# A change to a kernel

A Trainium2 kernel in raw Bass for eight cores. Each change is traced through the code before it is run; then its result is given, and at the end why.

## The inputs

From the reference program:

~~~python
kernel_name = 'mk_adj_resnorm_d1_adj_r2_4d41e1'
_drawn_inputs = setup_inputs
def setup_inputs(seed: int=0):
    np.random.seed(seed)
    _w = jnp.asarray
    def _rec_inputs():
        import jax
        import jax.numpy as jnp
        _gk = jax.random.key(seed)
        x = -0.003407 + 1.001 * jax.random.normal(jax.random.fold_in(_gk, 1), (64, 128, 64), jnp.float32)
        _w = (1.0 + jnp.arange(128, dtype=jnp.float32)) ** (-0.5)
        _w = _w / _w.mean()
        _pij = jnp.clip(0.125 * _w[:, None] * _w[None, :], 0.0, 1.0)
        _a = jax.random.uniform(jax.random.fold_in(_gk, 2), (64, 128, 128)) < _pij
        _a = jnp.logical_or(_a, jnp.swapaxes(_a, -1, -2))
        _a = jnp.logical_or(_a, jnp.eye(128, dtype=bool))
        _af = _a.astype(jnp.float32)
        _af = _af * jax.random.uniform(jax.random.fold_in(_gk, 3), (64, 128, 128), jnp.float32, 0.05, 0.999994)
        adj = _af
        return (x, adj)
    x, adj = _rec_inputs()
    def _L0_gnn_setup():
        import jax, jax.numpy as jnp
        import numpy as np
        B, N, F_IN, H = (4, 256, 64, 128)
        key = jax.random.key(seed)
        ks = jax.random.split(key, 14)
        s = lambda fan_in: 1.0 / np.sqrt(fan_in)
        inp = {'x': jax.random.normal(ks[0], (B, N, F_IN), dtype=jnp.float32), 'adj': jax.random.uniform(ks[1], (B, N, N), dtype=jnp.float32), 'skip_conn': 0, 'W_e1': jax.random.uniform(ks[2], (2 * F_IN, H), minval=-s(2 * F_IN), maxval=s(2 * F_IN)), 'b_e1': jax.random.uniform(ks[3], (H,), minval=-s(2 * F_IN), maxval=s(2 * F_IN)), 'W_e2': jax.random.uniform(ks[4], (H, H), minval=-s(H), maxval=s(H)), 'b_e2': jax.random.uniform(ks[5], (H,), minval=-s(H), maxval=s(H)), 'W_n1': jax.random.uniform(ks[6], (H, H), minval=-s(H), maxval=s(H)), 'b_n1': jax.random.uniform(ks[7], (H,), minval=-s(H), maxval=s(H)), 'W_n2': jax.random.uniform(ks[8], (H, H), minval=-s(H), maxval=s(H)), 'b_n2': jax.random.uniform(ks[9], (H,), minval=-s(H), maxval=s(H)), 'W_out': jax.random.uniform(ks[10], (F_IN + H, F_IN), minval=-s(F_IN + H), maxval=s(F_IN + H)), 'b_out': jax.random.uniform(ks[11], (F_IN + H,), minval=-s(F_IN + H), maxval=s(F_IN + H))[:F_IN]}
        return inp
    _L0_gnn_all = _L0_gnn_setup()
    _L0_gnn_in = {k: v for k, v in _L0_gnn_all.items() if k in ('W_e1', 'b_e1', 'W_e2', 'b_e2', 'W_n1', 'b_n1', 'W_n2', 'b_n2', 'W_out', 'b_out')}
    del _L0_gnn_all
    return {'x': x, 'adj': adj, 'L0_gnn_W_e1': _L0_gnn_in['W_e1'], 'L0_gnn_b_e1': _L0_gnn_in['b_e1'], 'L0_gnn_W_e2': _L0_gnn_in['W_e2'], 'L0_gnn_b_e2': _L0_gnn_in['b_e2'], 'L0_gnn_W_n1': _L0_gnn_in['W_n1'], 'L0_gnn_b_n1': _L0_gnn_in['b_n1'], 'L0_gnn_W_n2': _L0_gnn_in['W_n2'], 'L0_gnn_b_n2': _L0_gnn_in['b_n2'], 'L0_gnn_W_out': _L0_gnn_in['W_out'], 'L0_gnn_b_out': _L0_gnn_in['b_out']}
def setup_inputs(seed=0):
    import zlib
    import numpy as np
    out = dict(_drawn_inputs(seed))
    spreads = {}
    factors = {'L0_gnn_b_e1': 4.353, 'L0_gnn_b_n1': 8.0, 'L0_gnn_b_n2': 3.846}
    for name, (base, spread) in spreads.items():
        noise = np.random.default_rng([zlib.crc32(name.encode()), seed]).standard_normal(out[name].shape)
        drawn = base * np.exp(spread * noise) if base else spread * noise
        out[name] = jnp.asarray(drawn.astype(out[name].dtype))
    for name, factor in factors.items():
        out[name] = (out[name] * factor).astype(out[name].dtype)
    return out
~~~

## The kernel

This version passes the check below.

~~~python
from contextlib import ExitStack
import concourse.bass as bass
from concourse import mybir
ALU = mybir.AluOpType
ACT = mybir.ActivationFunctionType
F32 = mybir.dt.float32
BF16 = mybir.dt.bfloat16
CORES = 8
TJ = 8
BANK = 512
Z_RING = 3
Y_RING = 5
P_RING = 3
A_RING = 6
CHUNK = 4
FIRST_TILES = 8
WIDE = (1, 3, 5, 7, 9, 11, 13)
LAST_WIDE = (1, 3, 5, 7, 9, 11, 13)
DIRECT = ()
FIRST_Y = 3
WARM_UP = 4
DMA = 16
LN_EPS = 1e-5
GROUPS = ((0, 1), (2, 3), (4, 5), (6,), (7,))
PARTS = ((1, 5), (5, 8))
PE_EARLY = (6, 9, 16, 18, 24)
ACT_EARLY = ((0, 3), (0, 4), (1, 0), (1, 1), (1, 5))
PE_NODE = (4, 7, 10)
ACT_BIAS, ACT_PREP, ACT_NODE, ACT_ROOT = (0, 6), (1, 2), (2, 4), 5
DVE_NORM = (26, 27, 28, 29, 30)
def build_gnn(nc, x_ones, adj_t, adj_n, adj_first, pack, edge_pack, node_pack, out_pack, out):
    K, B, N = x_ones.shape
    F = K - 1
    H = edge_pack.shape[0]
    TILES = N // TJ
    PAIRS = TILES // 2
    ALL = TILES * B
    CHUNKS = ALL // CHUNK
    HALF = BANK // N
    assert N == 128 and H == 128 and TJ == 2 * HALF and CHUNK == 4 and TILES % CHUNK == 0
    assert sum(GROUPS, ()) == tuple(range(B)) and all(len(g) <= 2 for g in GROUPS)
    with ExitStack() as ctx:
        def sb(name, shape, dt=F32):
            return ctx.enter_context(nc.sbuf_tensor(name, shape, dt))
        def ps(name, shape):
            return ctx.enter_context(nc.psum_tensor(name, shape, F32))
        def sem(name):
            return ctx.enter_context(nc.semaphore(name))
        first_pack = sb("first_pack", [K, 2 * H + N])
        w_v, w_u = first_pack[:, 0:H], first_pack[:, H:2 * H]
        first_x = first_pack[:, 2 * H:2 * H + N]
        edge_sb = sb("edge_sb", [H, H + 1])
        w_e2, b_e2 = edge_sb[:, 0:H], edge_sb[:, H:H + 1]
        node_sb = sb("node_sb", [H, 2 * H + F + 2])
        w_n1, w_n2 = node_sb[:, 0:H], node_sb[:, H:2 * H]
        w_out_h = node_sb[:, 2 * H:2 * H + F]
        b_n1, b_n2 = node_sb[:, 2 * H + F:2 * H + F + 1], node_sb[:, 2 * H + F + 1:2 * H + F + 2]
        out_sb = sb("out_sb", [K, 2 * F])
        w_out_x, eye = out_sb[:, 0:F], out_sb[:, F:2 * F]
        neg_b_e2 = sb("neg_b_e2", [H, 1])
        mean_x = sb("mean_x", [K, 1])
        mean_h = sb("mean_h", [H, 1])
        spare_x = sb("spare_x", [K, F])
        spare_h = sb("spare_h", [H, F])
        x_sb = sb("x_sb", [K, B, N])
        adj_nat = sb("adj_nat", [N, B, N])
        adj_wide = sb("adj_wide", [H, A_RING, CHUNK, TJ, N])
        first_vu = sb("first_vu", [H, 2, N])
        v = sb("v", [H, B, N])
        u = sb("u", [H, B, N])
        b_wide = sb("b_wide", [H, N])
        b_rows = sb("b_rows", [N, H])
        agg = sb("agg", [H, B, N])
        y_ring = sb("y_ring", [H, Y_RING, 2 * TJ, N])
        prod = sb("prod", [H, P_RING, TJ, N])
        node1 = sb("node1", [H, 2 * N])
        node2 = sb("node2", [H, 2 * N])
        squares = sb("squares", [N, 2, F])
        total = sb("total", [N, 2])
        var4 = sb("var4", [N, 2])
        inv2 = sb("inv2", [N, 2])
        std = sb("std", [N, 2])
        rstd = sb("rstd", [N, 2])
        quarter_eps = sb("quarter_eps", [N, 1])
        y_out = sb("y_out", [N, 2, 2, F])
        root_in = sb("root_in", [N, 1])
        zeros = sb("zeros", [H, BANK], BF16)
        z_ps = ps("z_ps", [H, Z_RING, TJ, N])
        act_bank = ps("act_bank", [H, BANK])
        first_ps = act_bank[:, 0:2 * N]
        wide_sums = act_bank[:, 2 * N:4 * N].rearrange("p (s n) -> p s n", s=2)
        node_bank = ps("node_bank", [H, BANK])
        node_ps = node_bank[:, 0:2 * N]
        dev_ps = node_bank[:, 2 * N:2 * N + 2 * F]
        std2 = node_bank[:, 2 * N + 2 * F:2 * N + 2 * F + 2]
        first_pack_in = sem("first_pack_in")
        edge_pack_in = sem("edge_pack_in")
        node_pack_in = sem("node_pack_in")
        out_pack_in = sem("out_pack_in")
        x_in = sem("x_in")
        adj_nat_in = sem("adj_nat_in")
        neg_b_set = sem("neg_b_set")
        root_in_set = sem("root_in_set")
        zeros_set = sem("zeros_set")
        eps_set = sem("eps_set")
        tile_in = [sem(f"tile_in_{t}") for t in range(FIRST_TILES)]
        half_in = [sem(f"half_in_{k}") for k in range(2 * A_RING - FIRST_TILES // 2)]
        adj_in = [sem(f"adj_in_{s}") for s in range(A_RING)]
        vu_done = sem("vu_done")
        first_saved = sem("first_saved")
        early_mm = sem("early_mm")
        early_saved = sem("early_saved")
        b_wide_set = sem("b_wide_set")
        first_y_dve = sem("first_y_dve")
        first_y_act = sem("first_y_act")
        y_sum = sem("y_sum")
        y_ready = sem("y_ready")
        z_ready = sem("z_ready")
        z_free = sem("z_free")
        wide_summed = sem("wide_summed")
        wide_saved = sem("wide_saved")
        eye_added = sem("eye_added")
        means_done = sem("means_done")
        out_weights_set = sem("out_weights_set")
        node_mm = sem("node_mm")
        node_act = sem("node_act")
        squared = sem("squared")
        root_done = sem("root_done")
        norm_step = sem("norm_step")
        stored = [sem(f"stored_{s}") for s in range(2)]
        NORM = len(DVE_NORM)
        LAST = len(GROUPS) - 1
        ends = {group[-1] + 1: g for g, group in enumerate(GROUPS)}
        def wide(tile):
            return tile % TILES in (LAST_WIDE if tile // TILES == B - 1 else WIDE)
        def direct(pair):
            return pair > 2 and pair % PAIRS in DIRECT
        def relus(pair):
            return sum(not direct(n) for n in range(1, pair + 1))
        def wides(tile):
            return sum(wide(n) for n in range(tile + 1))
        def freed(tile, half):
            before = sum(1 if wide(n) else 2 for n in range(tile))
            return before + (1 if wide(tile) else half + 1)
        def vu_saves(b):
            return 0 if b == 0 else 2 if b < PARTS[1][0] else 4
        def v_of(b):
            return v[:, b, :] if b else first_vu[:, 0, :]
        def u_of(b):
            return u[:, b, :] if b else first_vu[:, 1, :]
        def flat(a):
            return a.rearrange("p b n -> p (b n)")
        block = ctx.enter_context(nc.Block())
        @block.sync
        def _(sp):
            def first_tile(t):
                dst = adj_wide[:, t // CHUNK, t % CHUNK].rearrange("p j i -> p (j i)")
                sp.dma_start(dst, adj_first[t]).then_inc(tile_in[t], DMA)
            def first_half(k):
                t = FIRST_TILES + 2 * k
                src = adj_t[t // TILES, t % TILES * TJ:(t % TILES + 2) * TJ, :].rearrange("j i -> (j i)")
                dst = adj_wide[:, t // CHUNK, t % CHUNK:t % CHUNK + 2].rearrange("p t j i -> p (t j i)")
                sp.dma_start(dst, src.partition_broadcast(H)).then_inc(half_in[k], DMA)
            def adj_chunk(c):
                sp.wait_ge(z_free, freed((c - A_RING) * CHUNK + CHUNK - 1, 1))
                b, q = divmod(c, TILES // CHUNK)
                src = adj_t[b, q * CHUNK * TJ:(q + 1) * CHUNK * TJ, :].rearrange("j i -> (j i)")
                sp.dma_start(adj_wide[:, c % A_RING].rearrange("p t j i -> p (t j i)"),
                             src.partition_broadcast(H)).then_inc(adj_in[c % A_RING], DMA)
            def store(g):
                first, size = GROUPS[g][0], len(GROUPS[g])
                sp.wait_ge(norm_step, NORM * (g + 1))
                sp.dma_start(out[first:first + size].rearrange("b n f -> n b f"), y_out[:, g % 2, 0:size, :]
                             ).then_inc(stored[g % 2], DMA)
            sp.dma_start(first_pack[:], pack).then_inc(first_pack_in, DMA)
            for t in range(5):
                first_tile(t)
            sp.dma_start(x_sb[:], x_ones).then_inc(x_in, DMA)
            for t in range(5, FIRST_TILES):
                first_tile(t)
            for k in range(len(half_in)):
                first_half(k)
                if k == 1:
                    sp.dma_start(node_sb[:], node_pack).then_inc(node_pack_in, DMA)
                    sp.dma_start(out_sb[:], out_pack).then_inc(out_pack_in, DMA)
                if k == 3:
                    sp.dma_start(adj_nat[:], adj_n).then_inc(adj_nat_in, DMA)
            for c in range(A_RING, CHUNKS):
                adj_chunk(c)
                if c == 19:
                    store(0)
                if c == 27:
                    store(1)
            for g in range(2, LAST + 1):
                store(g)
            sp.wait_ge(stored[0], DMA * (LAST // 2 + 1))
            sp.wait_ge(stored[1], DMA * ((LAST + 1) // 2))
        @block.gpsimd
        def _(pool):
            for pair in range(FIRST_Y // 2, PAIRS * B):
                b, p = divmod(pair, PAIRS)
                if pair == FIRST_Y // 2:
                    pool.wait_ge(first_saved, 1)
                if b and p == 0:
                    pool.wait_ge(early_saved, vu_saves(b))
                if pair >= Y_RING:
                    pool.wait_ge(z_ready, 4 * (pair - Y_RING + 1))
                lo, at = max(0, FIRST_Y - 2 * pair) * TJ, p * 2 * TJ
                y = y_ring[:, pair % Y_RING, lo:, :]
                shape = [H, 2 * TJ - lo, N]
                if direct(pair):
                    for n in range(2 * TJ):
                        ins = nc.gpsimd.tensor_scalar(y[:, n, :], v_of(b), u_of(b)[:, at + n:at + n + 1], 0.0,
                                                      ALU.add, ALU.max)
                    ins.then_inc(y_sum, 1)
                else:
                    each_v = v_of(b).unsqueeze(1).broadcast_to(shape)
                    each_u = u_of(b)[:, at + lo:at + 2 * TJ].unsqueeze(2).broadcast_to(shape)
                    nc.gpsimd.tensor_tensor(y, each_v, each_u, ALU.add).then_inc(y_sum, 1)
                if pair == PAIRS + 1:
                    pool.wait_ge(out_pack_in, DMA)
                    nc.gpsimd.tensor_tensor(w_out_x, w_out_x, eye, ALU.add).then_inc(eye_added, 1)
        @block.scalar
        def _(act):
            act.dma_start(edge_sb[:], edge_pack).then_inc(edge_pack_in, DMA)
            act.wait_ge(root_in_set, 1)
            nc.scalar.activation(root_in[:], root_in[:], ACT.Sqrt)
            def first_y(tile):
                for n in range(TJ):
                    j = tile * TJ + n
                    ins = nc.scalar.activation(y_ring[:, tile // 2, tile % 2 * TJ + n, :], first_vu[:, 0, :],
                                               ACT.Relu, bias=first_vu[:, 1, j:j + 1])
                    if n % HALF == HALF - 1:
                        ins.then_inc(first_y_act, 1)
            def save_early(k):
                act.wait_ge(early_mm, k + 1)
                if k == 4:
                    nc.scalar.activation(b_rows[:], node_bank[:, 0:H], ACT.Copy).then_inc(early_saved, 1)
                    return
                lo, hi = PARTS[k // 2]
                dst = flat((u if k % 2 else v)[:, lo:hi])
                nc.scalar.activation(dst, node_bank[:, 0:(hi - lo) * N], ACT.Copy).then_inc(early_saved, 1)
            def relu_y(pair):
                act.wait_ge(y_sum, pair + 1 - FIRST_Y // 2)
                slot = y_ring[:, pair % Y_RING, max(0, FIRST_Y - 2 * pair) * TJ:, :]
                nc.scalar.activation(slot, slot, ACT.Relu).then_inc(y_ready, 1)
            def sum_wide(tile):
                b, t = divmod(tile, TILES)
                act.wait_ge(z_free, freed(tile, 1))
                for n in range(TJ):
                    p = prod[:, (wides(tile) - 1) % P_RING, n, :]
                    if b == B - 1:
                        to = agg[:, b, t * TJ + n:t * TJ + n + 1]
                    else:
                        to = wide_sums[:, b % 2, t * TJ + n:t * TJ + n + 1]
                    ins = nc.scalar.activation(p, p, ACT.Copy, accum_out=to)
                ins.then_inc(wide_summed, 1)
            def save_wide(b):
                act.wait_ge(wide_summed, wides(TILES * (b + 1) - 1))
                step, count = WIDE[1] - WIDE[0], len(WIDE)
                assert WIDE == tuple(range(WIDE[0], WIDE[-1] + 1, step))
                pieces = [a.rearrange("p (t n) -> p t n", n=TJ)[:, WIDE[0]:WIDE[-1] + 1:step, :]
                          for a in (agg[:, b, :], wide_sums[:, b % 2, :])]
                nc.scalar.activation(pieces[0], pieces[1], ACT.Copy).then_inc(wide_saved, 1)
            def spread_bias():
                act.wait_ge(zeros_set, 1)
                act.wait_ge(edge_pack_in, DMA)
                nc.scalar.activation(b_wide[:], zeros[:, 0:N], ACT.Identity, bias=b_e2).then_inc(b_wide_set, 1)
            def prepare():
                act.wait_ge(node_pack_in, DMA)
                nc.scalar.activation(spare_h[:], w_out_h, ACT.Copy, scale=-1.0 / F, accum_out=mean_h[:]
                                     ).then_inc(means_done, 1)
                act.wait_ge(eye_added, 1)
                nc.scalar.activation(spare_x[:], w_out_x, ACT.Copy, scale=-1.0 / F, accum_out=mean_x[:]
                                     ).then_inc(means_done, 1)
                act.wait_ge(means_done, 2)
                nc.scalar.activation(w_out_h, w_out_h, ACT.Identity, bias=mean_h[:]).then_inc(out_weights_set, 1)
                nc.scalar.activation(w_out_x, w_out_x, ACT.Identity, bias=mean_x[:]).then_inc(out_weights_set, 1)
            def node_relu(g, layer):
                dst, bias = ((node1, b_n1), (node2, b_n2))[layer]
                cols = len(GROUPS[g]) * N
                act.wait_ge(node_mm, 3 * g + layer + 1)
                nc.scalar.activation(dst[:, 0:cols], node_ps[:, 0:cols], ACT.Relu, bias=bias
                                     ).then_inc(node_act, 1)
            def root(g):
                size = len(GROUPS[g])
                act.wait_ge(node_mm, 3 * g + 3)
                if g:
                    act.wait_ge(norm_step, NORM * g)
                for k in range(size):
                    ins = nc.scalar.activation(squares[:, k, :], dev_ps[:, k * F:(k + 1) * F], ACT.Square,
                                               accum_out=total[:, k:k + 1])
                ins.then_inc(squared, 1)
                act.wait_ge(squared, g + 1)
                act.wait_ge(eps_set, 1)
                nc.scalar.activation(std2[:, 0:size], total[:, 0:size], ACT.Sqrt, bias=quarter_eps[:],
                                     scale=0.25 / F).then_inc(root_done, 1)
            act.wait_ge(vu_done, 1)
            nc.scalar.activation(first_vu[:].rearrange("p s n -> p (s n)"), first_ps, ACT.Copy
                                 ).then_inc(first_saved, 1)
            act.wait_ge(first_saved, 1)
            for tile in range(1, FIRST_Y):
                first_y(tile)
            relu_y(FIRST_Y // 2)
            for b in range(B):
                for p in range(PAIRS):
                    pair = PAIRS * b + p
                    if pair + 2 < PAIRS * B and not direct(pair + 2):
                        relu_y(pair + 2)
                    if b and p == 0:
                        save_wide(b - 1)
                    if b in ends and p in ACT_NODE:
                        node_relu(ends[b], ACT_NODE.index(p))
                    if b in ends and p == ACT_ROOT:
                        root(ends[b])
                    if (b, p) in ACT_EARLY:
                        save_early(ACT_EARLY.index((b, p)))
                    if (b, p) == ACT_BIAS:
                        spread_bias()
                    if (b, p) == ACT_PREP:
                        prepare()
                    for tile in (2 * pair, 2 * pair + 1):
                        if wide(tile):
                            sum_wide(tile)
            node_relu(LAST, 0)
            node_relu(LAST, 1)
            root(LAST)
        @block.vector
        def _(dve):
            nc.vector.memset(root_in[:], 1.0).then_inc(root_in_set, 1)
            nc.vector.memset(zeros[:], 0.0).then_inc(zeros_set, 1)
            nc.vector.memset(quarter_eps[:], 0.25 * LN_EPS).then_inc(eps_set, 1)
            dve.wait_ge(first_saved, 1)
            for n in range(TJ):
                ins = nc.vector.tensor_scalar(y_ring[:, 0, n, :], first_ps[:, 0:N], first_vu[:, 1, n:n + 1], 0.0,
                                              ALU.add, ALU.max)
                if n % HALF == HALF - 1:
                    ins.then_inc(first_y_dve, 1)
            dve.wait_ge(edge_pack_in, DMA)
            nc.vector.tensor_scalar(neg_b_e2[:], b_e2, -1.0, None, ALU.mult).then_inc(neg_b_set, 1)
            dve.wait_ge(neg_b_set, 1)
            def adj_landed(tile):
                c = tile // CHUNK
                if tile < FIRST_TILES:
                    dve.wait_ge(tile_in[tile], DMA)
                elif c < A_RING:
                    if tile % 2 == 0:
                        dve.wait_ge(half_in[(tile - FIRST_TILES) // 2], DMA)
                elif tile % CHUNK == 0:
                    dve.wait_ge(adj_in[c % A_RING], DMA * (c // A_RING))
            def adj_of(tile):
                return adj_wide[:, tile // CHUNK % A_RING, tile % CHUNK]
            def narrow_half(tile, half):
                b, t = divmod(tile, TILES)
                dve.wait_ge(z_ready, 2 * tile + half + 1)
                for n in range(half * HALF, (half + 1) * HALF):
                    j = t * TJ + n
                    e = z_ps[:, tile % Z_RING, n, :]
                    ins = nc.vector.scalar_tensor_tensor(
                        out=e, in0=e, scalar=neg_b_e2[:], in1=adj_of(tile)[:, n, :], op0=ALU.max,
                        op1=ALU.mult, accum_out=agg[:, b, j:j + 1])
                ins.then_inc(z_free, 1)
            def wide_whole(tile):
                dve.wait_ge(z_ready, 2 * tile + 2)
                if wides(tile) > P_RING:
                    dve.wait_ge(wide_summed, wides(tile) - P_RING)
                nc.vector.scalar_tensor_tensor(
                    out=prod[:, (wides(tile) - 1) % P_RING], in0=z_ps[:, tile % Z_RING], scalar=neg_b_e2[:],
                    in1=adj_of(tile), op0=ALU.max, op1=ALU.mult).then_inc(z_free, 1)
            def norm(g, step):
                size = len(GROUPS[g])
                if step == 0:
                    dve.wait_ge(squared, g + 1)
                    for k in range(size):
                        ins = nc.vector.tensor_scalar(var4[:, k:k + 1], total[:, k:k + 1], 0.25 / F, 0.25 * LN_EPS,
                                                      ALU.mult, ALU.add)
                if step == 1:
                    dve.wait_ge(root_done, g + 1)
                    ins = nc.vector.reciprocal(inv2[:, 0:size], std2[:, 0:size])
                if step == 2:
                    dve.wait_ge(norm_step, NORM * g + 2)
                    for k in range(size):
                        ins = nc.vector.scalar_tensor_tensor(
                            out=std[:, k:k + 1], in0=var4[:, k:k + 1], scalar=inv2[:, k:k + 1],
                            in1=std2[:, k:k + 1], op0=ALU.mult, op1=ALU.add)
                if step == 3:
                    dve.wait_ge(norm_step, NORM * g + 3)
                    ins = nc.vector.reciprocal(rstd[:, 0:size], std[:, 0:size])
                if step == 4:
                    dve.wait_ge(norm_step, NORM * g + 4)
                    if g >= 2:
                        dve.wait_ge(stored[g % 2], DMA * (g // 2))
                    for k in range(size):
                        ins = nc.vector.tensor_scalar(y_out[:, g % 2, k, :], dev_ps[:, k * F:(k + 1) * F],
                                                      rstd[:, k:k + 1], None, ALU.mult)
                ins.then_inc(norm_step, 1)
            for b in range(B):
                for t in range(TILES):
                    tile = TILES * b + t
                    adj_landed(tile)
                    for half in range(2):
                        if not wide(tile):
                            narrow_half(tile, half)
                        elif half == 1:
                            wide_whole(tile)
                        for step, at in enumerate(DVE_NORM):
                            if b in ends and at == 2 * t + half:
                                norm(ends[b], step)
            for step in range(NORM):
                norm(LAST, step)
        @block.tensor
        def _(pe):
            def first_products():
                pe.wait_ge(first_pack_in, DMA)
                nc.tensor.matmul(first_ps[:, 0:N], w_v, first_x, start=True, stop=True)
                nc.tensor.matmul(first_ps[:, N:2 * N], w_u, first_x, start=True, stop=True).then_inc(vu_done, 1)
            def early_product(k):
                if k == 0:
                    pe.wait_ge(x_in, DMA)
                else:
                    pe.wait_ge(early_saved, k)
                if k == 4:
                    pe.wait_ge(node_pack_in, DMA)
                    pe.wait_ge(b_wide_set, 1)
                    nc.tensor.matmul(node_bank[:, 0:H], b_wide[:], w_n1, start=True, stop=True).then_inc(early_mm, 1)
                    return
                lo, hi = PARTS[k // 2]
                nc.tensor.matmul(node_bank[:, 0:(hi - lo) * N], w_u if k % 2 else w_v, flat(x_sb[:, lo:hi]),
                                 start=True, stop=True).then_inc(early_mm, 1)
            def z_half(tile, half):
                pair = tile // 2
                if tile == 0:
                    pe.wait_ge(first_y_dve, half + 1)
                elif tile < FIRST_Y:
                    pe.wait_ge(first_y_act, 2 * (tile - 1) + half + 1)
                elif half == 0 and (tile % 2 == 0 or tile == FIRST_Y):
                    if direct(pair):
                        pe.wait_ge(y_sum, pair + 1 - FIRST_Y // 2)
                    else:
                        pe.wait_ge(y_ready, relus(pair))
                if tile >= Z_RING:
                    pe.wait_ge(z_free, freed(tile - Z_RING, half))
                at = tile % 2 * TJ + half * HALF
                y = y_ring[:, pair % Y_RING, at:at + HALF, :].rearrange("p j i -> p (j i)")
                z = z_ps[:, tile % Z_RING, half * HALF:(half + 1) * HALF, :].rearrange("p j i -> p (j i)")
                nc.tensor.matmul(z, w_e2, y, start=True, stop=True).then_inc(z_ready, 1)
            def node_product(g, layer):
                first, size = GROUPS[g][0], len(GROUPS[g])
                cols = size * N
                if layer == 0:
                    if g == 0:
                        pe.wait_ge(node_pack_in, DMA)
                        pe.wait_ge(early_saved, 5)
                        pe.wait_ge(adj_nat_in, DMA)
                    else:
                        pe.wait_ge(norm_step, NORM * g)
                    nc.tensor.matmul(node_ps[:, 0:cols], b_rows[:], flat(adj_nat[:, first:first + size]), start=True,
                                     stop=False)
                    pe.wait_ge(z_free, freed(TILES * (GROUPS[g][-1] + 1) - 1, 1))
                    if g == LAST:
                        pe.wait_ge(wide_summed, wides(ALL - 1))
                    else:
                        pe.wait_ge(wide_saved, GROUPS[g][-1] + 1)
                    nc.tensor.matmul(node_ps[:, 0:cols], w_n1, flat(agg[:, first:first + size]), start=False,
                                     stop=True).then_inc(node_mm, 1)
                if layer == 1:
                    pe.wait_ge(node_act, 2 * g + 1)
                    nc.tensor.matmul(node_ps[:, 0:cols], w_n2, node1[:, 0:cols], start=True, stop=True
                                     ).then_inc(node_mm, 1)
                if layer == 2:
                    if g == 0:
                        pe.wait_ge(out_weights_set, 2)
                    pe.wait_ge(node_act, 2 * g + 2)
                    for k, b in enumerate(GROUPS[g]):
                        dev = dev_ps[:, k * F:(k + 1) * F]
                        nc.tensor.matmul(dev, x_sb[:, b, :], w_out_x, start=True, stop=False)
                        mm = nc.tensor.matmul(dev, node2[:, k * N:(k + 1) * N], w_out_h, start=False, stop=True)
                    mm.then_inc(node_mm, 1)
            first_products()
            pe.wait_ge(zeros_set, 1)
            for _ in range(WARM_UP):
                nc.tensor.matmul(z_ps[:, 0, 0:HALF, :].rearrange("p j i -> p (j i)"), zeros[:, 0:H], zeros[:],
                                 start=True, stop=True)
            pe.wait_ge(edge_pack_in, DMA)
            for b in range(B):
                for t in range(TILES):
                    tile = TILES * b + t
                    for half in range(2):
                        z_half(tile, half)
                    if tile in PE_EARLY:
                        early_product(PE_EARLY.index(tile))
                    if b in ends and t in PE_NODE:
                        node_product(ends[b], PE_NODE.index(t))
            for layer in range(3):
                node_product(LAST, layer)
def kernel(x, adj, L0_gnn_W_e1, L0_gnn_b_e1, L0_gnn_W_e2, L0_gnn_b_e2, L0_gnn_W_n1, L0_gnn_b_n1,
           L0_gnn_W_n2, L0_gnn_b_n2, L0_gnn_W_out, L0_gnn_b_out):
    import numpy as np
    import concourse.bacc as bacc
    from concourse.bass_utils import run_bass_kernel_spmd
    def laid(a):
        return np.ascontiguousarray(a)
    def column(a):
        return laid(np.asarray(a).reshape(-1, 1))
    def row(a):
        return laid(np.asarray(a).reshape(1, -1))
    x, adj = np.asarray(x), np.asarray(adj)
    features, hidden = x.shape[2], np.asarray(L0_gnn_W_e2).shape[0]
    x_t, adj_t, adj_n = x.transpose(2, 0, 1), adj.transpose(0, 2, 1), adj.transpose(1, 0, 2)
    x_ones = np.concatenate([x_t, np.ones((1,) + x_t.shape[1:], x.dtype)])
    w_e1 = np.asarray(L0_gnn_W_e1)
    for_v = np.concatenate([w_e1[features:], np.zeros((1, hidden), w_e1.dtype)])
    for_u = np.concatenate([w_e1[:features], row(L0_gnn_b_e1)])
    edge_pack = np.concatenate([np.asarray(L0_gnn_W_e2), column(L0_gnn_b_e2)], axis=1)
    w_out, b_out = np.asarray(L0_gnn_W_out), row(L0_gnn_b_out)
    node_pack = np.concatenate([np.asarray(L0_gnn_W_n1), np.asarray(L0_gnn_W_n2), w_out[features:],
                                column(L0_gnn_b_n1), column(L0_gnn_b_n2)], axis=1)
    eye = np.concatenate([np.eye(features, dtype=x.dtype), np.zeros((1, features), x.dtype)])
    out_pack = np.concatenate([np.concatenate([w_out[:features], b_out]), eye], axis=1)
    weights = {"edge_pack": laid(edge_pack), "node_pack": laid(node_pack), "out_pack": laid(out_pack)}
    per_core = x.shape[0] // CORES
    in_maps = []
    for core in range(CORES):
        mine = slice(core * per_core, (core + 1) * per_core)
        pack = np.concatenate([for_v, for_u, x_ones[:, core * per_core]], axis=1)
        first_rows = adj_t[core * per_core, 0:FIRST_TILES * TJ].reshape(FIRST_TILES, 1, -1)
        adj_first = np.broadcast_to(first_rows, (FIRST_TILES, hidden, first_rows.shape[2]))
        in_maps.append({"x_ones": laid(x_ones[:, mine]), "adj_t": laid(adj_t[mine]), "adj_n": laid(adj_n[:, mine]),
                        "adj_first": laid(adj_first), "pack": laid(pack), **weights})
    nc = bacc.Bacc("TRN2", target_bir_lowering=False, num_devices=1)
    args = [nc.dram_tensor(name, a.shape, mybir.dt.from_np(a.dtype), kind="ExternalInput").ap()
            for name, a in in_maps[0].items()]
    out = nc.dram_tensor("out", (per_core,) + x.shape[1:], F32, kind="ExternalOutput").ap()
    build_gnn(nc, *args, out)
    result = run_bass_kernel_spmd(nc, in_maps, core_ids=list(range(CORES)))
    return np.concatenate([core["out"] for core in result.results], axis=0)
~~~

## The check

Each version is built for the chip and then run in the instruction-level simulator with its race detector on. The run must end, and the outputs must be finite and agree with the reference within bounds. A version can fail by a data race, a semaphore race, a deadlock, NaN or inf, wrong values, a read of memory that it has not written, or a refusal by the build. The simulator fills memory that was never written with NaN and refuses most reads of bytes that still belong to an earlier tile.

## Change 1, to the kernel above

~~~diff
--- before.py
+++ after.py
@@ -10,14 +10,15 @@
 BANK = 512
 Z_RING = 3
 Y_RING = 5
-P_RING = 3
-A_RING = 6
-CHUNK = 4
+P_RING = 4
+A_RING = 12
+CHUNK = 2
 FIRST_TILES = 8
-WIDE = (1, 3, 5, 7, 9, 11, 13)
-LAST_WIDE = (1, 3, 5, 7, 9, 11, 13)
-DIRECT = ()
+WIDE = ((1, 3, 5, 7, 9, 11, 13), (1, 3, 5, 7, 9, 11, 13), (3, 5, 7, 9, 11, 13), (1, 3, 5, 7, 9, 11, 13),
+        (3, 5, 7, 9, 11, 13), (1, 3, 5, 7, 9, 11, 13), (3, 5, 7, 9, 11, 13), (3, 5, 7, 9, 11, 13))
 FIRST_Y = 3
+LATE = 2
+RELU_LEAD = (2, 3, 5)
 WARM_UP = 4
 DMA = 16
 LN_EPS = 1e-5
@@ -25,9 +26,9 @@
 PARTS = ((1, 5), (5, 8))
 PE_EARLY = (6, 9, 16, 18, 24)
 ACT_EARLY = ((0, 3), (0, 4), (1, 0), (1, 1), (1, 5))
-PE_NODE = (4, 7, 10)
-ACT_BIAS, ACT_PREP, ACT_NODE, ACT_ROOT = (0, 6), (1, 2), (2, 4), 5
-DVE_NORM = (26, 27, 28, 29, 30)
+PE_NODE = (4, 9, 13)
+ACT_BIAS, ACT_PREP, ACT_NODE, ACT_ROOT = (0, 6), (1, 2), (2, 4), 6
+DVE_NORM = (29, 30, 30, 31, 31)
 def build_gnn(nc, x_ones, adj_t, adj_n, adj_first, pack, edge_pack, node_pack, out_pack, out):
     K, B, N = x_ones.shape
     F = K - 1
@@ -37,7 +38,7 @@
     ALL = TILES * B
     CHUNKS = ALL // CHUNK
     HALF = BANK // N
-    assert N == 128 and H == 128 and TJ == 2 * HALF and CHUNK == 4 and TILES % CHUNK == 0
+    assert N == 128 and H == 128 and TJ == 2 * HALF and TILES % CHUNK == 0 and FIRST_TILES % CHUNK == 0
     assert sum(GROUPS, ()) == tuple(range(B)) and all(len(g) <= 2 for g in GROUPS)
     with ExitStack() as ctx:
         def sb(name, shape, dt=F32):
@@ -90,9 +91,6 @@
         first_ps = act_bank[:, 0:2 * N]
         wide_sums = act_bank[:, 2 * N:4 * N].rearrange("p (s n) -> p s n", s=2)
         node_bank = ps("node_bank", [H, BANK])
-        node_ps = node_bank[:, 0:2 * N]
-        dev_ps = node_bank[:, 2 * N:2 * N + 2 * F]
-        std2 = node_bank[:, 2 * N + 2 * F:2 * N + 2 * F + 2]
         first_pack_in = sem("first_pack_in")
         edge_pack_in = sem("edge_pack_in")
         node_pack_in = sem("node_pack_in")
@@ -104,7 +102,6 @@
         zeros_set = sem("zeros_set")
         eps_set = sem("eps_set")
         tile_in = [sem(f"tile_in_{t}") for t in range(FIRST_TILES)]
-        half_in = [sem(f"half_in_{k}") for k in range(2 * A_RING - FIRST_TILES // 2)]
         adj_in = [sem(f"adj_in_{s}") for s in range(A_RING)]
         vu_done = sem("vu_done")
         first_saved = sem("first_saved")
@@ -132,11 +129,23 @@
         LAST = len(GROUPS) - 1
         ends = {group[-1] + 1: g for g, group in enumerate(GROUPS)}
         def wide(tile):
-            return tile % TILES in (LAST_WIDE if tile // TILES == B - 1 else WIDE)
-        def direct(pair):
-            return pair > 2 and pair % PAIRS in DIRECT
-        def relus(pair):
-            return sum(not direct(n) for n in range(1, pair + 1))
+            return tile % TILES in WIDE[tile // TILES]
+        def relu_lead(pair):
+            return min(RELU_LEAD[pair] if pair < len(RELU_LEAD) else pair + 3, PAIRS * B - 1)
+        def z_of(tile):
+            return z_ps[:, tile % Z_RING]
+        def rows(a):
+            return a.rearrange("p j i -> p (j i)")
+        def node_ps(g):
+            return (act_bank if g == LAST else node_bank)[:, 0:2 * N]
+        def dev_ps(g):
+            if g == LAST:
+                return z_of(ALL)[:, HALF, 0:2 * F]
+            return node_bank[:, 2 * N:2 * N + 2 * F]
+        def std2(g):
+            if g == LAST:
+                return z_of(ALL)[:, HALF + 1, 0:2]
+            return node_bank[:, 2 * N + 2 * F:2 * N + 2 * F + 2]
         def wides(tile):
             return sum(wide(n) for n in range(tile + 1))
         def freed(tile, half):
@@ -156,13 +165,9 @@
             def first_tile(t):
                 dst = adj_wide[:, t // CHUNK, t % CHUNK].rearrange("p j i -> p (j i)")
                 sp.dma_start(dst, adj_first[t]).then_inc(tile_in[t], DMA)
-            def first_half(k):
-                t = FIRST_TILES + 2 * k
-                src = adj_t[t // TILES, t % TILES * TJ:(t % TILES + 2) * TJ, :].rearrange("j i -> (j i)")
-                dst = adj_wide[:, t // CHUNK, t % CHUNK:t % CHUNK + 2].rearrange("p t j i -> p (t j i)")
-                sp.dma_start(dst, src.partition_broadcast(H)).then_inc(half_in[k], DMA)
             def adj_chunk(c):
-                sp.wait_ge(z_free, freed((c - A_RING) * CHUNK + CHUNK - 1, 1))
+                if c >= A_RING:
+                    sp.wait_ge(z_free, freed((c - A_RING) * CHUNK + CHUNK - 1, 1))
                 b, q = divmod(c, TILES // CHUNK)
                 src = adj_t[b, q * CHUNK * TJ:(q + 1) * CHUNK * TJ, :].rearrange("j i -> (j i)")
                 sp.dma_start(adj_wide[:, c % A_RING].rearrange("p t j i -> p (t j i)"),
@@ -178,18 +183,16 @@
             sp.dma_start(x_sb[:], x_ones).then_inc(x_in, DMA)
             for t in range(5, FIRST_TILES):
                 first_tile(t)
-            for k in range(len(half_in)):
-                first_half(k)
-                if k == 1:
+            for c in range(FIRST_TILES // CHUNK, CHUNKS):
+                adj_chunk(c)
+                if c == 8:
                     sp.dma_start(node_sb[:], node_pack).then_inc(node_pack_in, DMA)
                     sp.dma_start(out_sb[:], out_pack).then_inc(out_pack_in, DMA)
-                if k == 3:
+                if c == 14:
                     sp.dma_start(adj_nat[:], adj_n).then_inc(adj_nat_in, DMA)
-            for c in range(A_RING, CHUNKS):
-                adj_chunk(c)
-                if c == 19:
+                if c == 40:
                     store(0)
-                if c == 27:
+                if c == 56:
                     store(1)
             for g in range(2, LAST + 1):
                 store(g)
@@ -208,23 +211,17 @@
                 lo, at = max(0, FIRST_Y - 2 * pair) * TJ, p * 2 * TJ
                 y = y_ring[:, pair % Y_RING, lo:, :]
                 shape = [H, 2 * TJ - lo, N]
-                if direct(pair):
-                    for n in range(2 * TJ):
-                        ins = nc.gpsimd.tensor_scalar(y[:, n, :], v_of(b), u_of(b)[:, at + n:at + n + 1], 0.0,
-                                                      ALU.add, ALU.max)
-                    ins.then_inc(y_sum, 1)
-                else:
-                    each_v = v_of(b).unsqueeze(1).broadcast_to(shape)
-                    each_u = u_of(b)[:, at + lo:at + 2 * TJ].unsqueeze(2).broadcast_to(shape)
-                    nc.gpsimd.tensor_tensor(y, each_v, each_u, ALU.add).then_inc(y_sum, 1)
+                each_v = v_of(b).unsqueeze(1).broadcast_to(shape)
+                each_u = u_of(b)[:, at + lo:at + 2 * TJ].unsqueeze(2).broadcast_to(shape)
+                nc.gpsimd.tensor_tensor(y, each_v, each_u, ALU.add).then_inc(y_sum, 1)
                 if pair == PAIRS + 1:
                     pool.wait_ge(out_pack_in, DMA)
                     nc.gpsimd.tensor_tensor(w_out_x, w_out_x, eye, ALU.add).then_inc(eye_added, 1)
         @block.scalar
         def _(act):
-            act.dma_start(edge_sb[:], edge_pack).then_inc(edge_pack_in, DMA)
             act.wait_ge(root_in_set, 1)
             nc.scalar.activation(root_in[:], root_in[:], ACT.Sqrt)
+            act.dma_start(edge_sb[:], edge_pack).then_inc(edge_pack_in, DMA)
             def first_y(tile):
                 for n in range(TJ):
                     j = tile * TJ + n
@@ -249,17 +246,14 @@
                 act.wait_ge(z_free, freed(tile, 1))
                 for n in range(TJ):
                     p = prod[:, (wides(tile) - 1) % P_RING, n, :]
-                    if b == B - 1:
-                        to = agg[:, b, t * TJ + n:t * TJ + n + 1]
-                    else:
-                        to = wide_sums[:, b % 2, t * TJ + n:t * TJ + n + 1]
+                    to = wide_sums[:, b % 2, t * TJ + n:t * TJ + n + 1]
                     ins = nc.scalar.activation(p, p, ACT.Copy, accum_out=to)
                 ins.then_inc(wide_summed, 1)
             def save_wide(b):
                 act.wait_ge(wide_summed, wides(TILES * (b + 1) - 1))
-                step, count = WIDE[1] - WIDE[0], len(WIDE)
-                assert WIDE == tuple(range(WIDE[0], WIDE[-1] + 1, step))
-                pieces = [a.rearrange("p (t n) -> p t n", n=TJ)[:, WIDE[0]:WIDE[-1] + 1:step, :]
+                tiles = WIDE[b]
+                assert tiles == tuple(range(tiles[0], tiles[-1] + 1, 2))
+                pieces = [a.rearrange("p (t n) -> p t n", n=TJ)[:, tiles[0]:tiles[-1] + 1:2, :]
                           for a in (agg[:, b, :], wide_sums[:, b % 2, :])]
                 nc.scalar.activation(pieces[0], pieces[1], ACT.Copy).then_inc(wide_saved, 1)
             def spread_bias():
@@ -280,7 +274,7 @@
                 dst, bias = ((node1, b_n1), (node2, b_n2))[layer]
                 cols = len(GROUPS[g]) * N
                 act.wait_ge(node_mm, 3 * g + layer + 1)
-                nc.scalar.activation(dst[:, 0:cols], node_ps[:, 0:cols], ACT.Relu, bias=bias
+                nc.scalar.activation(dst[:, 0:cols], node_ps(g)[:, 0:cols], ACT.Relu, bias=bias
                                      ).then_inc(node_act, 1)
             def root(g):
                 size = len(GROUPS[g])
@@ -288,12 +282,12 @@
                 if g:
                     act.wait_ge(norm_step, NORM * g)
                 for k in range(size):
-                    ins = nc.scalar.activation(squares[:, k, :], dev_ps[:, k * F:(k + 1) * F], ACT.Square,
+                    ins = nc.scalar.activation(squares[:, k, :], dev_ps(g)[:, k * F:(k + 1) * F], ACT.Square,
                                                accum_out=total[:, k:k + 1])
                 ins.then_inc(squared, 1)
                 act.wait_ge(squared, g + 1)
                 act.wait_ge(eps_set, 1)
-                nc.scalar.activation(std2[:, 0:size], total[:, 0:size], ACT.Sqrt, bias=quarter_eps[:],
+                nc.scalar.activation(std2(g)[:, 0:size], total[:, 0:size], ACT.Sqrt, bias=quarter_eps[:],
                                      scale=0.25 / F).then_inc(root_done, 1)
             act.wait_ge(vu_done, 1)
             nc.scalar.activation(first_vu[:].rearrange("p s n -> p (s n)"), first_ps, ACT.Copy
@@ -305,8 +299,8 @@
             for b in range(B):
                 for p in range(PAIRS):
                     pair = PAIRS * b + p
-                    if pair + 2 < PAIRS * B and not direct(pair + 2):
-                        relu_y(pair + 2)
+                    for n in range(relu_lead(pair - 1) + 1 if pair else FIRST_Y // 2 + 1, relu_lead(pair) + 1):
+                        relu_y(n)
                     if b and p == 0:
                         save_wide(b - 1)
                     if b in ends and p in ACT_NODE:
@@ -322,6 +316,7 @@
                     for tile in (2 * pair, 2 * pair + 1):
                         if wide(tile):
                             sum_wide(tile)
+            save_wide(B - 1)
             node_relu(LAST, 0)
             node_relu(LAST, 1)
             root(LAST)
@@ -343,19 +338,19 @@
                 c = tile // CHUNK
                 if tile < FIRST_TILES:
                     dve.wait_ge(tile_in[tile], DMA)
-                elif c < A_RING:
-                    if tile % 2 == 0:
-                        dve.wait_ge(half_in[(tile - FIRST_TILES) // 2], DMA)
                 elif tile % CHUNK == 0:
-                    dve.wait_ge(adj_in[c % A_RING], DMA * (c // A_RING))
+                    dve.wait_ge(adj_in[c % A_RING], DMA * (c // A_RING + (c % A_RING >= FIRST_TILES // CHUNK)))
             def adj_of(tile):
                 return adj_wide[:, tile // CHUNK % A_RING, tile % CHUNK]
             def narrow_half(tile, half):
                 b, t = divmod(tile, TILES)
-                dve.wait_ge(z_ready, 2 * tile + half + 1)
                 for n in range(half * HALF, (half + 1) * HALF):
+                    if n % HALF == 0:
+                        dve.wait_ge(z_ready, 2 * tile + half + 1)
+                    if tile == ALL - 1 and n == TJ - LATE:
+                        dve.wait_ge(z_ready, 2 * ALL + 1)
                     j = t * TJ + n
-                    e = z_ps[:, tile % Z_RING, n, :]
+                    e = z_of(tile)[:, n, :] if n < TJ - LATE or tile < ALL - 1 else z_of(ALL)[:, n - TJ + LATE, :]
                     ins = nc.vector.scalar_tensor_tensor(
                         out=e, in0=e, scalar=neg_b_e2[:], in1=adj_of(tile)[:, n, :], op0=ALU.max,
                         op1=ALU.mult, accum_out=agg[:, b, j:j + 1])
@@ -365,7 +360,7 @@
                 if wides(tile) > P_RING:
                     dve.wait_ge(wide_summed, wides(tile) - P_RING)
                 nc.vector.scalar_tensor_tensor(
-                    out=prod[:, (wides(tile) - 1) % P_RING], in0=z_ps[:, tile % Z_RING], scalar=neg_b_e2[:],
+                    out=prod[:, (wides(tile) - 1) % P_RING], in0=z_of(tile), scalar=neg_b_e2[:],
                     in1=adj_of(tile), op0=ALU.max, op1=ALU.mult).then_inc(z_free, 1)
             def norm(g, step):
                 size = len(GROUPS[g])
@@ -376,13 +371,13 @@
                                                       ALU.mult, ALU.add)
                 if step == 1:
                     dve.wait_ge(root_done, g + 1)
-                    ins = nc.vector.reciprocal(inv2[:, 0:size], std2[:, 0:size])
+                    ins = nc.vector.reciprocal(inv2[:, 0:size], std2(g)[:, 0:size])
                 if step == 2:
                     dve.wait_ge(norm_step, NORM * g + 2)
                     for k in range(size):
                         ins = nc.vector.scalar_tensor_tensor(
                             out=std[:, k:k + 1], in0=var4[:, k:k + 1], scalar=inv2[:, k:k + 1],
-                            in1=std2[:, k:k + 1], op0=ALU.mult, op1=ALU.add)
+                            in1=std2(g)[:, k:k + 1], op0=ALU.mult, op1=ALU.add)
                 if step == 3:
                     dve.wait_ge(norm_step, NORM * g + 3)
                     ins = nc.vector.reciprocal(rstd[:, 0:size], std[:, 0:size])
@@ -391,7 +386,7 @@
                     if g >= 2:
                         dve.wait_ge(stored[g % 2], DMA * (g // 2))
                     for k in range(size):
-                        ins = nc.vector.tensor_scalar(y_out[:, g % 2, k, :], dev_ps[:, k * F:(k + 1) * F],
+                        ins = nc.vector.tensor_scalar(y_out[:, g % 2, k, :], dev_ps(g)[:, k * F:(k + 1) * F],
                                                       rstd[:, k:k + 1], None, ALU.mult)
                 ins.then_inc(norm_step, 1)
             for b in range(B):
@@ -404,10 +399,11 @@
                         elif half == 1:
                             wide_whole(tile)
                         for step, at in enumerate(DVE_NORM):
-                            if b in ends and at == 2 * t + half:
+                            if b in ends and ends[b] < LAST - 1 and at == 2 * t + half:
                                 norm(ends[b], step)
-            for step in range(NORM):
-                norm(LAST, step)
+            for g in (LAST - 1, LAST):
+                for step in range(NORM):
+                    norm(g, step)
         @block.tensor
         def _(pe):
             def first_products():
@@ -434,16 +430,23 @@
                 elif tile < FIRST_Y:
                     pe.wait_ge(first_y_act, 2 * (tile - 1) + half + 1)
                 elif half == 0 and (tile % 2 == 0 or tile == FIRST_Y):
-                    if direct(pair):
-                        pe.wait_ge(y_sum, pair + 1 - FIRST_Y // 2)
-                    else:
-                        pe.wait_ge(y_ready, relus(pair))
+                    pe.wait_ge(y_ready, pair + 1 - FIRST_Y // 2)
                 if tile >= Z_RING:
                     pe.wait_ge(z_free, freed(tile - Z_RING, half))
                 at = tile % 2 * TJ + half * HALF
-                y = y_ring[:, pair % Y_RING, at:at + HALF, :].rearrange("p j i -> p (j i)")
-                z = z_ps[:, tile % Z_RING, half * HALF:(half + 1) * HALF, :].rearrange("p j i -> p (j i)")
-                nc.tensor.matmul(z, w_e2, y, start=True, stop=True).then_inc(z_ready, 1)
+                y = y_ring[:, pair % Y_RING, at:at + HALF, :]
+                z = z_of(tile)[:, half * HALF:(half + 1) * HALF, :]
+                if tile < ALL - 1 or half == 0:
+                    nc.tensor.matmul(rows(z), w_e2, rows(y), start=True, stop=True).then_inc(z_ready, 1)
+                else:
+                    early = HALF - LATE
+                    nc.tensor.matmul(rows(z[:, 0:early]), w_e2, rows(y[:, 0:early]), start=True, stop=True
+                                     ).then_inc(z_ready, 1)
+                    pe.wait_ge(z_free, freed(ALL - Z_RING, 0))
+                    nc.tensor.matmul(rows(z_of(ALL)[:, 0:LATE]), w_e2, rows(y[:, early:]), start=True, stop=True
+                                     ).then_inc(z_ready, 1)
+            def out_x_product(g, k, b):
+                nc.tensor.matmul(dev_ps(g)[:, k * F:(k + 1) * F], x_sb[:, b, :], w_out_x, start=True, stop=False)
             def node_product(g, layer):
                 first, size = GROUPS[g][0], len(GROUPS[g])
                 cols = size * N
@@ -452,29 +455,31 @@
                         pe.wait_ge(node_pack_in, DMA)
                         pe.wait_ge(early_saved, 5)
                         pe.wait_ge(adj_nat_in, DMA)
+                    elif g < LAST:
+                        pe.wait_ge(norm_step, NORM * g)
                     else:
-                        pe.wait_ge(norm_step, NORM * g)
-                    nc.tensor.matmul(node_ps[:, 0:cols], b_rows[:], flat(adj_nat[:, first:first + size]), start=True,
+                        pe.wait_ge(z_free, freed(ALL - Z_RING, 1))
+                        for k, b in enumerate(GROUPS[g]):
+                            out_x_product(g, k, b)
+                        pe.wait_ge(wide_saved, B)
+                    nc.tensor.matmul(node_ps(g)[:, 0:cols], b_rows[:], flat(adj_nat[:, first:first + size]), start=True,
                                      stop=False)
                     pe.wait_ge(z_free, freed(TILES * (GROUPS[g][-1] + 1) - 1, 1))
-                    if g == LAST:
-                        pe.wait_ge(wide_summed, wides(ALL - 1))
-                    else:
-                        pe.wait_ge(wide_saved, GROUPS[g][-1] + 1)
-                    nc.tensor.matmul(node_ps[:, 0:cols], w_n1, flat(agg[:, first:first + size]), start=False,
+                    pe.wait_ge(wide_saved, GROUPS[g][-1] + 1)
+                    nc.tensor.matmul(node_ps(g)[:, 0:cols], w_n1, flat(agg[:, first:first + size]), start=False,
                                      stop=True).then_inc(node_mm, 1)
                 if layer == 1:
                     pe.wait_ge(node_act, 2 * g + 1)
-                    nc.tensor.matmul(node_ps[:, 0:cols], w_n2, node1[:, 0:cols], start=True, stop=True
+                    nc.tensor.matmul(node_ps(g)[:, 0:cols], w_n2, node1[:, 0:cols], start=True, stop=True
                                      ).then_inc(node_mm, 1)
                 if layer == 2:
                     if g == 0:
                         pe.wait_ge(out_weights_set, 2)
                     pe.wait_ge(node_act, 2 * g + 2)
                     for k, b in enumerate(GROUPS[g]):
-                        dev = dev_ps[:, k * F:(k + 1) * F]
-                        nc.tensor.matmul(dev, x_sb[:, b, :], w_out_x, start=True, stop=False)
-                        mm = nc.tensor.matmul(dev, node2[:, k * N:(k + 1) * N], w_out_h, start=False, stop=True)
+                        if g < LAST:
+                            out_x_product(g, k, b)
+                        mm = nc.tensor.matmul(dev_ps(g)[:, k * F:(k + 1) * F], node2[:, k * N:(k + 1) * N], w_out_h, start=False, stop=True)
                     mm.then_inc(node_mm, 1)
             first_products()
             pe.wait_ge(zeros_set, 1)
@@ -523,8 +528,8 @@
     for core in range(CORES):
         mine = slice(core * per_core, (core + 1) * per_core)
         pack = np.concatenate([for_v, for_u, x_ones[:, core * per_core]], axis=1)
-        first_rows = adj_t[core * per_core, 0:FIRST_TILES * TJ].reshape(FIRST_TILES, 1, -1)
-        adj_first = np.broadcast_to(first_rows, (FIRST_TILES, hidden, first_rows.shape[2]))
+        adj_rows = adj_t[core * per_core, 0:FIRST_TILES * TJ].reshape(FIRST_TILES, 1, -1)
+        adj_first = np.broadcast_to(adj_rows, (FIRST_TILES, hidden, adj_rows.shape[2]))
         in_maps.append({"x_ones": laid(x_ones[:, mine]), "adj_t": laid(adj_t[mine]), "adj_n": laid(adj_n[:, mine]),
                         "adj_first": laid(adj_first), "pack": laid(pack), **weights})
     nc = bacc.Bacc("TRN2", target_bir_lowering=False, num_devices=1)
~~~

### Trace

1. The diff, in order.
- Constants: `P_RING` 3→4, `A_RING` 6→12, `CHUNK` 4→2; `WIDE` becomes one tuple per batch; new `LATE`, `RELU_LEAD`; new node, root and norm positions.
- `node_ps(g)`, `dev_ps(g)`, `std2(g)`: the last group moves to `act_bank` and to `z_of(ALL)`.
- SP: `half_in` is removed; `adj_chunk` runs for c = 4..63; packs at c = 8 and `adj_nat` at 14, stores at 40 and 56.
- Pool: the direct branch goes. ACT: edge DMA after the Sqrt, new relu lead, batch 7 sums go to `wide_sums`, then `save_wide(B - 1)`.
- DVE: new `adj_in` count, late columns, norm(3) after the loop.
- PE: split last half, x product issued early for the last group. Host: one rename.

2. Sizes. TILES = 16, PAIRS = 8, ALL = 128, CHUNKS = 64. `adj_wide` still holds 24 tiles (98304 bytes). `prod` grows by 4096 bytes. With `y_ring` 40960, `prod` 16384 and about 30 KiB for the rest, the sum is well below the Trainium skill's usable 208 KiB. Eight `half_in` go and six `adj_in` come, so the semaphore count falls.

3. Does the adjacency count match its DMAs? Tiles 0..7 fill slots 0..3 on `tile_in`. Chunk 4 is the first on `adj_in[4]`: `c // A_RING + (c % A_RING >= 4)` = 1, wait 16. Chunk 12 is the first on `adj_in[0]`: 1 + 0, wait 16. Chunk 16 is the second on slot 4: 1 + 1, wait 32. Chunk 63, slot 3: 5 + 0; its chunks are 15, 27, 39, 51, 63, five. The reuse wait `freed((c - A_RING) * CHUNK + CHUNK - 1, 1)` covers both tiles of the old chunk, and DVE reached that value only after its own `adj_in` wait, so no two increments in flight share a semaphore.

4. Relu lead. `relu_y(1)` precedes the loop; pair 0 issues 2, pair 1 issues 3, pair 2 issues 4 and 5, pair 3 issues 6, pair 60 issues 63, later ranges are empty. Order is 1..63 without gaps, so `y_ready >= pair` is the right count, and `y_sum >= pair` likewise. Can the extra lead lock ACT? At pair p it needs Pool's pair p+3, which needs `z_ready` of pair p-2; ACT has already finished the relus for it and the sums through pair p-1. Pair 2's relu 5 needs `z_ready` 4, tiles 0 and 1. Pool's batch 1 needs `early_saved` 2, posted at (0,4), before ACT asks for pair 8 at (0,5). No cycle.

5. Wide tiles. `freed` and `wides` both call `wide(tile)` with the batch's tuple. `prod` slot reuse waits `wides(tile) - 4`, and ACT sums in order. Batch 2 leaves tile 1 narrow, and DVE writes it into `agg`; `save_wide` copies tiles 3..13 step 2 only, so it reads no unwritten column. The assert holds for both tuples. Batch 7 writes `wide_sums` plane 1 after batch 5's copy: that copy, issued at batch 6 start, posts `wide_saved` 6, PE waits for it before it posts `node_mm` 7, and ACT waits for `node_mm` 7 at batch 6, p = 2.

6. Node schedule, batch 2. PE layer 0 at tile 36 needs tile 31 freed and `wide_saved` 2, posted by ACT at p = 0. ACT p = 2 gives `node_act` 1; PE tile 41 issues layer 1; ACT p = 4 gives 2; PE tile 45 issues layer 2; ACT root at p = 6 waits `node_mm` 3. PE at tile 45 needs pair 22's relu, issued at p = 3, and tile 42 freed. ACT's earlier sum is tile 43, which DVE can do. DVE's norm begins after tile 46, and root precedes ACT's sum of tile 45. The steps at 30, 30, 31, 31 each wait on `norm_step`. This runs through.

7. Stores. Store(0) at c = 40 needs norm(0), done by tile 47, and chunk 40 itself waited for tile 57. Store(1) at c = 56 needs norm(1) at tile 79; the chunk waited for tile 89. Neither holds back a chunk that DVE needs first.

8. Last tile, 127, narrow, slot 1. Slot `z_of(128)` is slot 2, tile 125's. A slot is 4096 bytes, two banks. PE's half 0 makes `z_ready` 255, the first two rows of half 1 make 256, then `freed(125, 0)` is awaited (tile 125 is wide, so this means the whole tile), and the late two rows enter slot 2's first bank, 257. DVE waits 256 at n = 4 and 257 at n = 6, and reads `z_of(ALL)[:, 0]` and `[:, 1]`. Meanwhile DVE's n = 4, 5 are in slot 1's second bank: no shared bank. `z_free` still rises once per half.

9. Does the early `dev` product clash? `dev_ps(4)` is `z_of(ALL)[:, HALF, 0:128]`, slot 2's second bank, and `std2(4)` is in that bank's next row. PE waits `freed(125, 1)` first. The Trainium skill says a starting matmul clears bits across its own bank; the late matmul is in the other bank and the `node_ps(4)` matmuls are in `act_bank`, so the x partial sum survives until `start=False` adds to it. The `w_out_x` wait was taken in group 0.

10. `act_bank` at the end: ACT's sums and copy use its upper half. `pe.wait_ge(wide_saved, B)` precedes the first write there, and ACT next touches it after `node_mm` 13. DVE's old read of `first_ps` lies before many `z_free` waits of PE. Ordered.

11. Group 3's norm is now after the loop; is its state overwritten? Group 4 no longer uses `node_bank`. `total` is rewritten by root(4) only after `norm_step` 20. `node1` is rewritten after `node_mm` 13, beyond layer 1 of group 3; `node2` after 14, beyond 12. Norm(3) writes `y_out` plane 1 after `stored[1]` 16; norm(4) waits `stored[0]` 32, stores 0 and 2, the latter needing only `norm_step` 15. Root(4) waits for 20, which DVE posts without needing root(4). No cycle.

12. Remaining: the edge DMA only starts later, behind `root_in_set`, which DVE posts first. Operands keep fp32 and legal engines. The riskiest new access is the last group's `dev` and late columns in tile 125's slot; `pe.wait_ge(z_free, freed(ALL - Z_RING, 0))` before the late columns, `pe.wait_ge(z_free, freed(ALL - Z_RING, 1))` before `dev` and the bank split close it. No fault was found, so a pass is forecast.

Verdict before the run: it passes the check (chance of passing: 90 in 100).

### Result

The version passed the check. It also gave the right result on a Trainium2 chip.

## Why change 1 passed

A near version failed with a data race:

~~~text
PsumBankConflict: PSUM bank conflict (core 0): DVE READ(z_ps) and the earlier PE WRITE(z_ps) both use PSUM bank 3, partitions 0-31, and nothing orders them: the earlier instruction is PE instruction #294 and engine DVE is only synchronized with PE instructions through #293.
Prior Instruction I-2736 :  PE Matmult out=[dt.float32@z_ps_set+1792:[[3072, 128], [1, 256]]] in=[dt.float32@y_ring_set+7936:[[10240, 128], [1, 256]], dt.float32@edge_sb_set:[[129, 128], [1, 128]]] start_tensor_calc=True stop_tensor_calc=True tile_size=(128, 128) tile_position=(0, 0)  update:S[z_ready]++1
[cut]
~~~

From that version to this one (the hunks that bear on the fault; 3 others are left out):

~~~diff
--- before.py
+++ after.py
@@ -132,10 +133,18 @@
         def relu_lead(pair):
             return min(RELU_LEAD[pair] if pair < len(RELU_LEAD) else pair + 3, PAIRS * B - 1)
+        def z_of(tile):
+            return z_ps[:, tile % Z_RING]
+        def rows(a):
+            return a.rearrange("p j i -> p (j i)")
         def node_ps(g):
             return (act_bank if g == LAST else node_bank)[:, 0:2 * N]
         def dev_ps(g):
-            return (act_bank if g == LAST else node_bank)[:, 2 * N:2 * N + 2 * F]
+            if g == LAST:
+                return z_of(ALL)[:, HALF, 0:2 * F]
+            return node_bank[:, 2 * N:2 * N + 2 * F]
         def std2(g):
-            return (act_bank if g == LAST else node_bank)[:, 2 * N + 2 * F:2 * N + 2 * F + 2]
+            if g == LAST:
+                return z_of(ALL)[:, HALF + 1, 0:2]
+            return node_bank[:, 2 * N + 2 * F:2 * N + 2 * F + 2]
         def wides(tile):
             return sum(wide(n) for n in range(tile + 1))
@@ -339,8 +348,8 @@
                     if n % HALF == 0:
                         dve.wait_ge(z_ready, 2 * tile + half + 1)
-                    if tile == ALL - 1 and n == TJ - 2:
+                    if tile == ALL - 1 and n == TJ - LATE:
                         dve.wait_ge(z_ready, 2 * ALL + 1)
                     j = t * TJ + n
-                    e = z_ps[:, tile % Z_RING, n, :]
+                    e = z_of(tile)[:, n, :] if n < TJ - LATE or tile < ALL - 1 else z_of(ALL)[:, n - TJ + LATE, :]
                     ins = nc.vector.scalar_tensor_tensor(
                         out=e, in0=e, scalar=neg_b_e2[:], in1=adj_of(tile)[:, n, :], op0=ALU.max,
@@ -426,10 +435,15 @@
                     pe.wait_ge(z_free, freed(tile - Z_RING, half))
                 at = tile % 2 * TJ + half * HALF
-                y = y_ring[:, pair % Y_RING, at:at + HALF, :].rearrange("p j i -> p (j i)")
-                z = z_ps[:, tile % Z_RING, half * HALF:(half + 1) * HALF, :].rearrange("p j i -> p (j i)")
-                parts = 2 if tile == ALL - 1 and half == 1 else 1
-                for k in range(parts):
-                    some = slice(k * BANK // parts, (k + 1) * BANK // parts)
-                    nc.tensor.matmul(z[:, some], w_e2, y[:, some], start=True, stop=True).then_inc(z_ready, 1)
+                y = y_ring[:, pair % Y_RING, at:at + HALF, :]
+                z = z_of(tile)[:, half * HALF:(half + 1) * HALF, :]
+                if tile < ALL - 1 or half == 0:
+                    nc.tensor.matmul(rows(z), w_e2, rows(y), start=True, stop=True).then_inc(z_ready, 1)
+                else:
+                    early = HALF - LATE
+                    nc.tensor.matmul(rows(z[:, 0:early]), w_e2, rows(y[:, 0:early]), start=True, stop=True
+                                     ).then_inc(z_ready, 1)
+                    pe.wait_ge(z_free, freed(ALL - Z_RING, 0))
+                    nc.tensor.matmul(rows(z_of(ALL)[:, 0:LATE]), w_e2, rows(y[:, early:]), start=True, stop=True
+                                     ).then_inc(z_ready, 1)
             def out_x_product(g, k, b):
                 nc.tensor.matmul(dev_ps(g)[:, k * F:(k + 1) * F], x_sb[:, b, :], w_out_x, start=True, stop=False)
@@ -445,7 +459,8 @@
                         pe.wait_ge(norm_step, NORM * g)
                     else:
-                        pe.wait_ge(wide_saved, B)
+                        pe.wait_ge(z_free, freed(ALL - Z_RING, 1))
                         for k, b in enumerate(GROUPS[g]):
                             out_x_product(g, k, b)
+                        pe.wait_ge(wide_saved, B)
                     nc.tensor.matmul(node_ps(g)[:, 0:cols], b_rows[:], flat(adj_nat[:, first:first + size]), start=True,
                                      stop=False)
~~~

The change could most easily have broken at the last tile, 127. Its second half is split into two matmuls so that DVE can begin on the first two rows while PE computes the last two. Tile 127 uses `z_ps` slot 1, and rows 4 to 7 of that slot are one PSUM bank, bank 3.

The near version wrote both parts there. DVE, released by the first part's `z_ready`, could read bank 3 while PE was still writing the second part. The message shows this: a write of `[1, 256]` at `z_ps_set+1792`, which is 1024 + 3 × 256, the second part, with DVE synchronized only through the instruction before. The columns are disjoint, but the Trainium skill's PSUM page makes the bank and quadrant the unit of conflict.

In this version the second part goes to `rows(z_of(ALL)[:, 0:LATE])`, the first bank of slot 2, and DVE reads it through `z_of(ALL)[:, n - TJ + LATE, :]` after `dve.wait_ge(z_ready, 2 * ALL + 1)`. `pe.wait_ge(z_free, freed(ALL - Z_RING, 0))` keeps PE off slot 2 until DVE has finished tile 125. The last group's `dev_ps` and `std2` lie in slot 2's other bank, behind `freed(ALL - Z_RING, 1)`.

The trace in hindsight. The forecast was right. Step 8 decided it: the late two rows go to slot 2's first bank while DVE works in slot 1's second; the near version's message reports the same two accesses, both in slot 1's second bank. Step 9 closed the neighbouring risk, the last group's partial sum in slot 2's second bank.

Step 2's semaphore count is true. It says "Eight `half_in` go and six `adj_in` come"; `2 * A_RING - FIRST_TILES // 2` with the old `A_RING` of 6 is 12 − 4 = 8, and `adj_in` goes from 6 to 12, so the counts stand and the net is two fewer.

One step is false in a detail. Step 6 says that the norm steps at 30, 30, 31, 31 "each wait on `norm_step`". The first of them, step 1, waits on `dve.wait_ge(root_done, g + 1)`; only steps 2, 3 and 4 wait on `norm_step`. The order still holds, because `root(g)` posts `root_done` after it writes `std2(g)`, and step 2 waits for `NORM * g + 2`, which covers steps 0 and 1.

The pass settles the open doubts on the relu lead and the `adj_in` counts in the simulator; the right result on the chip was reported as well.

To carry over. When a matmul's output is split so that another engine can start on the first part, check that the part still being written lies in a different PSUM bank from the part being read, and that a wait frees the bank it moves to; disjoint columns are not enough.
